# A change to a kernel

A Trainium2 kernel in raw Bass. Each change is traced through the code before it is run; then its result is given, and at the end why.

## The inputs

From the reference program:

~~~python
kernel_name = 'mk_perceiver_d1_seqx_r4_82c844'
~~~

The reference program's inputs, by name, type and shape:

~~~text
x: float32 [1, 256, 512]
ctx_2048: float32 [1, 4096, 512]
L0_xattn_Wq: float32 [512, 512]
L0_xattn_bq: float32 [512]
L0_xattn_Wkv: float32 [512, 1024]
L0_xattn_bkv: float32 [1024]
L0_xattn_Wp: float32 [512, 512]
L0_xattn_bp: float32 [512]
L0_attn_W_D_Q: float32 [512, 384]
L0_attn_W_U_Q: float32 [384, 2048]
L0_attn_W_Q_R: float32 [384, 1024]
L0_attn_W_D_KV: float32 [512, 128]
L0_attn_W_U_K: float32 [128, 2048]
L0_attn_W_K_R: float32 [512, 1024]
L0_attn_W_U_V: float32 [128, 2048]
L0_attn_W_O: float32 [2048, 512]
L0_ffn_w_gate: float32 [2048, 512]
L0_ffn_w_up: float32 [2048, 512]
L0_ffn_w_down: float32 [512, 2048]
~~~

## The kernel

This version passes the check below. Parts that the changes do not touch are left out, as marked.

~~~python
from contextlib import ExitStack
import math
import numpy as np
import concourse.bass as bass
# ... lines 5 to 10 stand in the diff
AX = mybir.AxisListType.X
P = 128
D = 512
N = 256
QT = N // P
M = 4096
KC = D // P
H, HD = 16, 32
G = 4
HG = H // G
TOK = 512
STEPS = M // TOK
SLOTS = 2 * HG
UNITS = H * QT
SCW = 1024
# ... lines 26 to 31 stand in the diff
DCQ, DCV = 384, 128
QC = DCQ // P
I = 2048
IB = I // P
def build(nc, x, ctxT, wkv, bkvT, wq, bq, wp, bp, wdq, wuq, wqr, wdkv, wuk, wkr, wuv, wo,
          wg, wu, wd, ident, identb, rotate, cosT, sinT, had, out):
    with ExitStack() as es:
        sk_dram = nc.dram_tensor("key_scales", [G, P, P], F32).ap()
        ARENA = 208896 // 4
# ... lines 41 to 47 stand in the diff
            if len(shape) == 2:
                ap = ap.rearrange("p (a b) -> p a b", a=shape[0])
            elif len(shape) == 3:
                ap = ap.rearrange("p (a b c) -> p a b c", a=shape[0], b=shape[1])
            return ap
        def place(nbytes):
            off = top[0]
            top[0] += (nbytes + 31) // 32 * 32
            assert top[0] <= ARENA * 4, top[0]
            return off
        o_ctx = place(4 * KC * M)
        o_v32 = place(4 * M)
        o_skb = place(3 * 4 * M // 2)
        o_sc = place(2 * 4 * M)
        o_p = place(2 * M)
        o_pt = place(2 * M)
        o_kt = place(2 * 2 * M)
        o_vi = place(2 * 2 * M)
        o_wkv = place(4 * 2 * KC * P)
        o_k32 = place(2 * 4 * TOK)
        o_kb = place(2 * 2 * TOK)
# ... lines 69 to 78 stand in the diff
        p_int = at(o_p, [M], BF16)
# ... lines 80 to 86 stand in the diff
        qT = at(o_qt, [G, N], BF16)
        o_all = at(o_oall, [QT, D])
        wq_sb = at(o_sc, [KC, D])
        x_sb = at(o_sc + 8192, [QT, D])
        xn = at(o_sc + 12288, [QT, D])
        xnT = at(o_sc + 16384, [KC, N])
        q32 = at(o_sc + 20480, [QT, D])
        bq_sb = at(o_sc + 24576, [D])
        qb = at(o_sc + 26624, [QT, D], BF16)
        id32 = small([P])
        idb = small([P], BF16)
        bkv_sb = small([2 * G])
        stats = small([QT, 6])
        mv = small([QT, 2])
        rstd = small([QT])
        qmax = small([QT * H])
# ... lines 103 to 108 stand in the diff
        vmax = small([STEPS])
        sv = small([G])
        vinv = small([G])
        smax = small([2, NCH])
        mfin = small([2])
        ebias = small([2])
        rsum = small([UNITS, 2])
        rtot = small([UNITS])
        rinv = small([UNITS])
        ps = es.enter_context(nc.psum_tensor("ps", [P, 8, 512], F32))
        def sem(name):
# ... lines 120 to 125 stand in the diff
        chain = sem("dve_chain")
        achain = sem("act_chain")
        s_std, s_xn, s_xnT, s_xnTe, s_q, s_qb, s_qT, s_qTe = (sem(n) for n in (
            "std_done", "xn_done", "xnT_psum", "xnT_sbuf", "q_psum", "qb_done", "qT_psum", "qT_sbuf"))
        s_var = sem("var_done")
        kmax, kscale, kinvs = sem("k_max"), sem("k_scale"), sem("k_inverse")
        kproj, kevac, kx, kxu, kbr, kbt, kbe = (sem(n) for n in (
            "k_projected", "k_evacuated", "k_turned", "k_scaled", "k_rounded", "k_back", "k_stored"))
        vscale, vunit, kunit = sem("v_scales"), sem("v_units"), sem("k_units")
        vproj, vevac, vabs, vint, vtr, vst = (sem(n) for n in (
            "v_projected", "v_evacuated", "v_absmax", "v_rounded", "v_turned", "v_stored"))
        skt, sktE = sem("sk_turned"), sem("sk_evacuated")
        scs, scu, mf, eb, ex, pr = (sem(n) for n in (
            "scores_psum", "scores_scaled", "max_done", "exp_bias", "exp_done", "p_rounded"))
        rt, ri = sem("sum_done"), sem("sum_inverse")
        tp, tdve, tact, pv, pvu = (sem(n) for n in (
            "p_turned", "pT_by_dve", "pT_by_act", "pv_psum", "pv_used"))
        off = o_ctx
        mla = {}
        for name, shape in (("dq", [KC, DCQ]), ("dkv", [KC, DCV]), ("kr", [KC, NH * DR]), ("qr", [QC, NH * DR]),
                            ("uk", [NH * DH]), ("uq", [QC, NH * DH]), ("uv", [NH * DH])):
            mla[name] = at(off, shape)
            off += 4 * int(np.prod(shape))
        assert off <= o_skb
        WCH = 2048
        wg32 = at(o_ctx + 8192, [KC, I])
        wu32 = at(o_ctx + 8192 + 32768, [KC, I])
        wgb = [at(o_ctx + o, [I], BF16) for o in (0, 4096, 8192, 12288)]
        wub = [at(o_ctx + o, [I], BF16) for o in (73728, 77824, 40960, 45056)]
        wdb = [at(o_ctx + 57344 + 4096 * k, [WCH], BF16) for k in range(4)]
        wd32 = [at(o_ctx + o, [WCH]) for o in (16384, 24576, 32768, 49152)]
        wp_sb = at(o_skb, [G, D])
        bp_sb = at(o_skb + 8192, [D])
        xr = at(o_skb + 10240, [QT, D])
        oTx = at(o_skb + 14336, [G, N])
        xn2 = at(o_skb + 18432, [QT, D])
        xnT2 = at(o_skb + 22528, [KC, N])
        qccT = at(o_skb + 26624, [4, N])
        cos_sb = at(o_skb + 30720, [N])
        sin_sb = at(o_skb + 31744, [N])
        wo_sb = at(o_skb, [NH, D])
        tt = [at(o_skb, [QT, I]), at(o_skb + 16384, [QT, I])]
        rest = o_skb + 32768
# ... lines 169 to 174 left out
        xi = at(rest + 11776, [QT, D], BF16)
        xiT = at(rest + 13824, [KC, N], BF16)
        sil = at(rest + 15872, [4, D])
# ... lines 178 to 181 left out
        assert rest + 24064 <= o_p and o_ctx + 73728 + 8192 <= o_skb
        qbT = at(o_p, [NH, N])
        v2 = at(o_p + 16384, [QT, NH * DH])
        kbT = at(o_p + 32768, [NH, N])
        qrT = at(o_p + 49152, [NH // 2, N])
        krT = at(o_p + 57344, [NH // 2, N])
# ... lines 188 to 202 left out
        ld_a = {n: sem("ld_w_" + n) for n in mla}
        ld_xr, ld_wp, ld_rope = sem("ld_xr"), sem("ld_wp"), sem("ld_rope")
        ld_wo, ld_g, ld_u = sem("ld_wo"), sem("ld_gate"), sem("ld_up")
        ld_d = [sem(f"ld_down{k}") for k in range(4)]
        oxt, oxe, wpp, oxp, x1s = (sem(n) for n in ("ox_turned", "ox_stored", "wp_scaled", "ox_projected", "x1_done"))
        pj, pja, pjd, rp, rpu = (sem(n) for n in ("job_done", "job_by_act", "job_by_dve", "rotated", "rope_done"))
        sc2, nb2, ex2, pn2, pt2, pe2, av2, as2, wo2 = (sem(n) for n in (
            "scores2", "bias2", "exp2", "p2_scaled", "p2_turned", "p2_stored", "av2", "av2_stored", "wo2_done"))
        ones_s, wgs, wum, gq = sem("ones_set"), sem("w_summed"), sem("w_mean"), sem("gate_up_rounded")
        xis, xit, xie, gp, ga, gd = (sem(n) for n in (
            "xi_done", "xi_turned", "xi_stored", "gate_up_psum", "silu_done", "gated"))
        wdclip, wdsc, wdr, wdch, tern = sem("down_clipped"), sem("down_scale"), sem("down_rounded"), sem("pool_chain"), sem("ternary_steps")
        fwp, bfd, bfp = sem("butterflies_by_pool"), sem("butterfly_steps"), sem("butterfly_steps_by_pool")
        fw, ut, ue, hp, ye, tis, tit, tie, dn, fin, st_out = (sem(n) for n in (
# ... lines 217 to 223 left out
        def butterflies(eng, t, cols, mark, done):
            for stage in range(4):
                src, dst = tt[stage % 2], tt[(stage + 1) % 2]
                a, b = (m[:, t, :].rearrange("p (n two m w) -> p n two m w", two=2, m=1 << stage, w=P)
                        for m in (src, dst))
                eng.tensor_tensor(b[:, :, 0, :, cols], a[:, :, 0, :, cols], a[:, :, 1, :, cols],
                                  ALU.add).then_inc(mark, 1)
                eng.tensor_tensor(b[:, :, 1, :, cols], a[:, :, 0, :, cols], a[:, :, 1, :, cols],
                                  ALU.subtract).then_inc(mark, 1)
                eng.wait_ge(mark, 8 * t + 2 * stage + 2)
            eng.sem_inc(done, 1)
        def pairs(dst, w, src, kc, blocks):
            return [(dst[:, b:b + 2, :], [(lambda k, m=m: w(k, m), src, kc) for m in (b, b + 1)])
                    for b in range(0, blocks, 2)]
        def jobs():
# ... lines 239 to 242 left out
            out = [(qccT[:, 0:2, :], [(lambda k, m=m: mla["dq"][:, k, m * P:(m + 1) * P], x_of, KC) for m in (0, 1)]),
                   (qccT[:, 2:4, :], [(lambda k: mla["dq"][:, k, 2 * P:3 * P], x_of, KC),
                                      (lambda k: mla["dkv"][:, k, :], x_of, KC)])]
            out += pairs(krT, col("kr"), x_of, KC, NH // 2)
# ... lines 247 to 255 left out
        JOBS = jobs()
        NJ = len(JOBS)
        KR0, QR0, UK0, UQ0, V0 = 2, 6, 10, 18, 26
        NROPE = NH // 2
        need_w = {0: ["dq"], 1: ["dkv"], KR0: ["kr"], QR0: ["qr"], UK0: ["uk"], UQ0: ["uq"], V0: ["uv"]}
        block = es.enter_context(nc.Block())
        SLOT0, SLOT_END = -SLOTS, UNITS + 3
        def tasks(s):
            g = (s + SLOTS) // SLOTS
            i = (s + SLOTS) % SLOTS
# ... lines 266 to 271 stand in the diff
            sp.dma_start(id32[:, :], ident).then_inc(ld_const, 16)
# ... lines 273 to 305 stand in the diff
                sp.dma_start(mla[name], src).then_inc(ld_a[name], 16)
            sp.wait_ge(pj, UQ0)
            sp.dma_start(wg32, wg).then_inc(ld_g, 16)
            sp.wait_ge(pj, NJ)
            sp.wait_ge(rpu, NROPE)
            sp.dma_start(wo_sb, wo).then_inc(ld_wo, 16)
            sp.dma_start(wu32, wu).then_inc(ld_u, 16)
            for k in range(4):
                sp.wait_ge(tern, 3 * (KC if k < 3 else KC + 2))
                sp.dma_start(wd32[k], wd[:, k]).then_inc(ld_d[k], 16)
            for t in range(QT):
                sp.wait_ge(fin, t + 1)
                sp.dma_start(out.rearrange("(t p) d -> t p d", p=P)[t], x1[:, t, :]).then_inc(st_out, 16)
            sp.wait_ge(st_out, 16 * QT)
# ... lines 320 to 323 left out
        def p_bank(u, q):
            return 5 if u >= UNITS - SLOTS and q % 2 else 4
        @block.tensor
        def _(pe):
            pe.wait_ge(ld_const, 48)
            read = {}
            def free(bank):
                if bank in read:
                    pe.wait_ge(*read[bank])
            def turn_latents():
                for t in range(QT):
                    pe.wait_ge(s_xn, t + 1)
                    for k in range(KC):
                        last = pe.transpose(ps[:, t, k * P:(k + 1) * P], xn[:, t, k * P:(k + 1) * P], id32[:, :])
                    last.then_inc(s_xnT, 1)
            def project_queries():
                pe.wait_ge(ld_wq, 16)
                pe.wait_ge(s_xnTe, QT)
                for t in range(QT):
                    for k in range(KC):
                        last = pe.matmul(ps[:, t, :], xnT[:, k, t * P:(t + 1) * P], wq_sb[:, k, :],
                                         start=(k == 0), stop=(k == KC - 1))
# ... lines 346 to 351 stand in the diff
                                            qb[:, t, g * P:(g + 1) * P], idb[:, :])
                last.then_inc(s_qT, 1)
            def project(g, t, ks):
                v, j = t // STEPS, t % STEPS
                n = g * 2 * STEPS + t
# ... lines 357 to 372 stand in the diff
                n = g * STEPS + j
                bank = turn_bank(n)
                pe.wait_ge(kevac, n + 1)
                free(bank)
                for b in range(4):
                    last = pe.transpose(ps[:, bank, b * P:(b + 1) * P], k32[:, n % 2, b * P:(b + 1) * P], id32[:, :])
                last.then_inc(kx, 1)
                read[bank] = (kxu, n + 1)
            def turn_back(g, j):
                if not 0 <= j < STEPS:
                    return
                free(6)
# ... lines 385 to 390 left out
                read[6] = (kbe, n + 1)
            def turn_scales(g, t):
                if t == STEPS + 3:
                    free(6)
                    pe.wait_ge(kxu, (g + 1) * STEPS)
                    pe.transpose(ps[:, 6, 0:P], skall[:, :], id32[:, :]).then_inc(skt, 1)
                    read[6] = (sktE, g + 1)
            def scores(u, c):
                h, t = u // QT, u % QT
                g, r = h // HG, 32 * (h % HG)
                n = u * NCH + c
# ... lines 402 to 405 left out
                elif n == 1:
                    free(3)
# ... lines 408 to 414 left out
            def turn_p(u, q):
                if q == 0:
                    pe.wait_ge(pr, u + 1)
                bank = p_bank(u, q)
                free(bank)
                for b in range(8):
                    last = pe.transpose(ps[:, bank, :].bitcast(BF16)[:, b * P:(b + 1) * P],
                                        p_int[:, (8 * q + b) * P:(8 * q + b + 1) * P], idb[:, :])
                last.then_inc(tp, 1)
                read[bank] = (tdve, u + 1) if q in BY_DVE else (tact, 3 * u + q)
            def values(u):
                h = u // QT
                g, r = h // HG, 32 * (h % HG)
                free(6)
                pe.wait_ge(tdve, u + 1)
                pe.wait_ge(tact, 3 * u + 3)
                pe.wait_ge(vst, NCH * (g + 1))
# ... lines 432 to 434 left out
                last.then_inc(pv, 1)
                read[6] = (pvu, u + 1)
            def turn_values(g, c):
                free(6)
                pe.wait_ge(vint, NCH * g + c + 1)
                for b in range(8):
                    last = pe.transpose(ps[:, 6, :].bitcast(BF16)[:, b * P:(b + 1) * P],
# ... lines 442 to 453 stand in the diff
                if 0 <= s - 3 < UNITS:
                    values(s - 3)
                if todo:
                    project(g, t0, [0])
                if late:
                    turn_p(s - 2, 0)
                if todo:
                    project(g, t0, [1])
                if now:
                    scores(s, 1)
                if todo:
                    project(g, t0, [2, 3])
# ... lines 466 to 469 left out
                if now and s % SLOTS < 2:
                    turn_values(s // SLOTS, 2 * (s % SLOTS))
                if todo:
                    turn_back(g, t0 - 2)
                    turn_scales(g, t0)
                if now:
                    scores(s, 2)
                if todo:
                    project(g, t1, [0])
# ... lines 479 to 485 stand in the diff
                if todo:
                    project(g, t1, [2, 3])
                if late:
                    turn_p(s - 2, 3)
                if s == SLOT0:
                    project_queries()
                if s == SLOT0 + 3:
                    turn_queries()
                if todo:
                    turn_back(g, t0 - 1)
                    turn_scales(g, t1)
                if now and s % SLOTS < 2:
                    turn_values(s // SLOTS, 2 * (s % SLOTS) + 1)
            for t in range(QT):
                pe.wait_ge(pvu, UNITS)
                for g in range(G):
                    last = pe.transpose(ps[:, t, g * P:(g + 1) * P], o_all[:, t, g * P:(g + 1) * P], id32[:, :])
                last.then_inc(oxt, 1)
            pe.wait_ge(wpp, G)
            for t in range(QT):
                pe.wait_ge(oxe, t + 1)
                for g in range(G):
                    last = pe.matmul(ps[:, 2 + t, :], oTx[:, g, t * P:(t + 1) * P], wp_sb[:, g, :],
                                     start=(g == 0), stop=(g == G - 1))
                last.then_inc(oxp, 1)
            for t in range(QT):
                pe.wait_ge(s_xn, QT + t + 1)
                for k in range(KC):
                    last = pe.transpose(ps[:, 4 + t, k * P:(k + 1) * P], xn2[:, t, k * P:(k + 1) * P], id32[:, :])
# ... lines 515 to 517 left out
            for n, (dst, products) in enumerate(JOBS):
# ... lines 519 to 526 left out
                for b, (lhs, rhs, kc) in enumerate(products):
# ... lines 528 to 532 left out
                if r is not None:
# ... lines 534 to 653 left out
        def _(dve):
            linked = [0]
            def link(ins):
                linked[0] += 1
                ins.then_inc(chain, 1)
                dve.wait_ge(chain, linked[0])
            def round_to(dst, src, mark):
                dve.tensor_scalar(dst, src, MAGIC, -MAGIC, ALU.add, ALU.add).then_inc(mark, 1)
            def layernorm(src, dst, n):
# ... lines 663 to 668 left out
                for t in range(QT):
                    dve.tensor_scalar(dst[:, t, :], src[:, t, :], mv[:, t, 0:1], rstd[:, t:t + 1],
                                      ALU.subtract, ALU.mult).then_inc(s_xn, 1)
# ... lines 672 to 690 left out
            def key_max(g, j):
# ... lines 692 to 697 left out
                dve.tensor_reduce(scale_place(j), turned_keys(n), AX, ALU.max,
                                  apply_absolute_value=True).then_inc(kmax, 1)
# ... lines 700 to 705 left out
            def key_inverse(g, j):
# ... lines 707 to 709 left out
                dve.reciprocal(kinv[:, :].rearrange("p (t h) -> p t h", t=4), scale_place(j)).then_inc(kinvs, 1)
            def key_units(g, j):
# ... lines 712 to 715 left out
                dve.tensor_tensor(k32[:, n % 2, :].rearrange("p (a d) -> p a d", d=HD), turned_keys(n),
                                  kinv[:, :].unsqueeze(2).broadcast_to([P, H, HD]), ALU.mult).then_inc(kxu, 1)
            def max_values(g, j):
# ... lines 719 to 721 left out
                link(dve.tensor_reduce(vmax[:, j:j + 1], v32[:, j * TOK:(j + 1) * TOK], AX, ALU.max,
                                       apply_absolute_value=True))
                if j == STEPS - 1:
                    link(dve.tensor_reduce(sv[:, g:g + 1], vmax[:, :], AX, ALU.max))
                    link(dve.tensor_scalar(sv[:, g:g + 1], sv[:, g:g + 1], 1.0 / 127.0, 1e-8, ALU.mult, ALU.max))
                    dve.reciprocal(vinv[:, g:g + 1], sv[:, g:g + 1]).then_inc(vscale, 1)
            def scale_scores(u, c):
                h, n = u // QT, u * NCH + c
# ... lines 730 to 737 left out
                dve.tensor_tensor_reduce(
                    sc[:, u % 2, c * SCW:(c + 1) * SCW],
                    ps[:, 2 * (n % 2):2 * (n % 2) + 2, :].rearrange("p a b -> p (a b)"),
                    skb[:, half % 3, a:a + SCW], 1.0, -3.0e38, ALU.mult, ALU.max,
                    smax[:, u % 2, c:c + 1]).then_inc(scu, 1)
            def score_max(u):
                dve.wait_ge(scu, (u + 1) * NCH)
                dve.tensor_reduce(mfin[:, u % 2:u % 2 + 1], smax[:, u % 2, :], AX, ALU.max).then_inc(mf, 1)
            def exp_bias(u):
# ... lines 747 to 750 left out
                dve.tensor_scalar(ebias[:, u % 2:u % 2 + 1], mfin[:, u % 2:u % 2 + 1], nsq[:, i:i + 1], LN255,
                                  ALU.mult, ALU.add).then_inc(eb, 1)
            def exp_sum(u):
                dve.tensor_tensor(rtot[:, u:u + 1], rsum[:, u, 0:1], rsum[:, u, 1:2], ALU.add).then_inc(rt, 1)
            def out_scale(u):
                dve.wait_ge(rt, u + 1)
                dve.reciprocal(rinv[:, u:u + 1], rtot[:, u:u + 1]).then_inc(ri, 1)
# ... lines 758 to 764 left out
                dve.wait_ge(tp, n + 1)
                if u:
                    dve.wait_ge(pv, u)
                dve.tensor_copy(pT[:, 8 * q:8 * q + 8, :].rearrange("p a b -> p (a b)").bitcast(I32),
                                ps[:, p_bank(u, q), :].bitcast(I32)).then_inc(tdve, 1)
            def store_out(u):
                h, t = u // QT, u % QT
                dve.wait_ge(ri, u + 1)
# ... lines 773 to 785 stand in the diff
                key_scale(g, t0 - 1)
                if 0 <= s - 3 < UNITS:
                    store_out(s - 3)
                if late:
                    store_pT(s - 2, 0)
                key_inverse(g, t0 - 1)
                if now:
# ... lines 793 to 798 stand in the diff
                if now:
                    scale_scores(s, 3)
                key_scale(g, t0)
                if now:
                    score_max(s)
                key_inverse(g, t0)
# ... lines 805 to 810 stand in the diff
                    out_scale(s - 1)
                max_values(g, t0 - STEPS)
                if t0 == 2 * STEPS - 2:
                    max_values(g, STEPS - 1)
                if s == SLOT0 + 2:
                    round_queries()
            dve.wait_ge(ld_wp, 32)
            dve.wait_ge(ld_xr, 16)
            for g in range(G):
                dve.tensor_scalar(wp_sb[:, g, :], wp_sb[:, g, :], sv[:, g:g + 1], None, ALU.mult).then_inc(wpp, 1)
            for t in range(QT):
                link(dve.tensor_tensor(xr[:, t, :], xr[:, t, :], bp_sb, ALU.add))
            for t in range(QT):
                dve.wait_ge(oxp, t + 1)
                link(dve.tensor_tensor(x1[:, t, :], ps[:, 2 + t, :], xr[:, t, :], ALU.add))
            layernorm(x1, xn2, 1)
            dve.memset(ones, 1.0).then_inc(ones_s, 1)
            def rope(r):
                raw = rope_raw(r)
                dve.wait_ge(rp, r + 1)
                link(dve.tensor_tensor(rtmp, ps[:, 6 + r % 2, :].rearrange("p (a b) -> p a b", a=2),
                                       sin_sb.unsqueeze(1).broadcast_to([P, 2, N]), ALU.mult))
                link(dve.tensor_tensor(raw, raw, cos_sb.unsqueeze(1).broadcast_to([P, 2, N]), ALU.mult))
                link(dve.tensor_tensor(raw, raw, rtmp, ALU.add))
                dve.sem_inc(rpu, 1)
            for n in range(NJ):
                dst, products = JOBS[n]
                if n % 2:
                    dve.wait_ge(pj, n + 1)
                    if len(products) == 2:
                        dve.tensor_copy(dst, ps[:, n % 6, :].rearrange("p (a b) -> p a b", a=2)).then_inc(pjd, 1)
                    else:
                        dve.tensor_copy(dst, ps[:, n % 6, :]).then_inc(pjd, 1)
                if n == UQ0 - 1:
                    dve.wait_ge(ld_rope, 48)
                if rope_after(n) is not None:
                    rope(rope_after(n))
            def ternary(i):
                c, step = i // 3, i % 3
                a, k = c // KC, c % KC
# ... lines 851 to 855 left out
                if step == 0:
                    dve.tensor_scalar(w, w, winv[:, a:a + 1], MAGIC, ALU.mult, ALU.add).then_inc(tern, 1)
                elif step == 1:
# ... lines 859 to 861 left out
            def mean_of(a, total):
                link(dve.tensor_scalar(wmean[:, a:a + 1], total, 1.0 / (I * D), EPS, ALU.mult, ALU.max))
                link(dve.reciprocal(winv[:, a:a + 1], wmean[:, a:a + 1]))
            for i in range(NH + 3):
                h = i - 1
                if 0 <= h < NH:
                    dve.wait_ge(ex2, h + 1)
                    link(dve.reciprocal(sum2[:, h % 2, :], sum2[:, h % 2, :]))
                    for t in range(QT):
                        ins = dve.tensor_scalar(e2[:, h % 2, t, :], e2[:, h % 2, t, :], sum2[:, h % 2, t:t + 1],
                                                None, ALU.mult)
                    ins.then_inc(pn2, 1)
                if i < NH:
# ... lines 875 to 879 left out
                    dve.tensor_scalar(nmax2[:, i % 2, :], nmax2[:, i % 2, :], -DH ** -0.5, None,
                                      ALU.mult).then_inc(nb2, 1)
# ... lines 882 to 907 left out
            for t in range(QT):
                ins = dve.tensor_tensor(x1[:, t, :], x1[:, t, :], ps[:, 6 + t, :], ALU.add)
# ... lines 910 to 912 left out
            for t in range(QT):
                ins = dve.tensor_reduce(amax[:, t:t + 1], xn3[:, t, :], AX, ALU.max, apply_absolute_value=True)
            link(ins)
            scales_of(slice(0, QT))
            for t in range(QT):
                ins = to_units(xn3[:, t, :], t)
# ... lines 919 to 921 left out
            for a in range(2):
                ins = dve.tensor_scalar(deq[:, a, :], amax[:, :], wmean[:, a:a + 1], None, ALU.mult)
            link(ins)
            dve.sem_inc(wum, 1)
            def gated(n):
                t, c = n // 4, n % 4
                dve.wait_ge(ga, n + 1)
                dve.scalar_tensor_tensor(tt[0][:, t, c * 512:(c + 1) * 512], ps[:, 4 + n % 4, :],
                                         deq[:, 1, t:t + 1], sil[:, n % 4, :], ALU.mult, ALU.mult).then_inc(gd, 1)
# ... lines 931 to 935 left out
            for t in range(QT):
# ... lines 937 to 940 left out
                for half in range(2):
                    part = slice(half * I // 2, (half + 1) * I // 2)
                    clip(ti[:, t, part], y_sb[:, t, part]).then_inc(tis, 1)
                link(dve.tensor_scalar(deq[:, 2, t:t + 1], amax[:, t:t + 1], wmean[:, 2:3], None, ALU.mult))
            for t in range(QT):
                dve.wait_ge(dn, t + 1)
                dve.scalar_tensor_tensor(x1[:, t, :], ps[:, 2 + t, :], deq[:, 2, t:t + 1], x1[:, t, :],
                                         ALU.mult, ALU.add).then_inc(fin, 1)
        @block.gpsimd
        def _(pool):
            def round_keys(g, j):
# ... lines 952 to 956 left out
                pool.tensor_scalar(k, k, 1.0, MAGIC, ALU.mult, ALU.add).then_inc(kunit, 1)
# ... lines 958 to 960 left out
                pool.tensor_scalar(kb[:, n % 2, :], k, 1.0, -MAGIC, ALU.mult, ALU.add).then_inc(kbr, 1)
            def round_values(g, c):
                n = NCH * g + c
                v = v32[:, c * SCW:(c + 1) * SCW]
                pool.wait_ge(vscale, g + 1)
                pool.tensor_scalar(v, v, vinv[:, g:g + 1], MAGIC, ALU.mult, ALU.add).then_inc(vunit, 1)
                pool.wait_ge(vunit, n + 1)
                if n >= 2:
                    pool.wait_ge(vtr, n - 1)
                pool.tensor_scalar(vb[:, c % 2, :], v, 1.0, -MAGIC, ALU.mult, ALU.add).then_inc(vint, 1)
            for s in range(SLOT0, SLOT_END):
                todo = tasks(s)
                if 0 <= s < UNITS and s % SLOTS == 0:
                    for c in range(3):
                        round_values(s // SLOTS, c)
                if todo:
                    round_keys(todo[0][0], todo[0][1] - 1)
                    round_keys(todo[0][0], todo[0][1])
                if 0 <= s < UNITS and s % SLOTS == 0:
                    round_values(s // SLOTS, 3)
            pool.wait_ge(wdsc, 1)
            for k in range(5):
                if k < 4:
                    pool.tensor_scalar(wd32[k], wd32[k], winv[:, 2:3], MAGIC, ALU.mult, ALU.add).then_inc(wdch, 1)
                if k:
                    pool.wait_ge(wdclip, k)
                    pool.wait_ge(tern, 3 * (KC + (3 if k < 3 else 4)))
                    pool.tensor_scalar(wdb[k - 1], wd32[k - 1], 1.0, -MAGIC, ALU.mult, ALU.add).then_inc(wdr, 1)
            for t in range(QT):
                pool.wait_ge(gd, 4 * t + 4)
                butterflies(pool, t, slice(BF, P), bfp, fwp)
        @block.scalar
        def _(act):
# ... lines 994 to 996 left out
            def store_latents():
                for t in range(QT):
                    act.wait_ge(s_xnT, t + 1)
                    act.activation(xnT[:, :, t * P:(t + 1) * P], ps[:, t, :].rearrange("p (k a) -> p k a", k=KC),
                                   ACT.Copy).then_inc(s_xnTe, 1)
            def store_queries():
                act.wait_ge(s_qT, 1)
                act.activation(qT.rearrange("p g (t a) -> p g t a", t=QT),
                               ps[:, 2, :].bitcast(BF16).rearrange("p (t g a) -> p g t a", t=QT, g=G),
                               ACT.Copy).then_inc(s_qTe, 1)
            def store_projection(g, t):
                j = t % STEPS
                n = g * STEPS + j
                bank = proj_bank(g * 2 * STEPS + t)
                if t < STEPS:
                    act.wait_ge(kproj, n + 1)
# ... lines 1013 to 1024 stand in the diff
                    act.wait_ge(kbt, g * STEPS + t - 1)
                    if g >= 2 and t == 2:
                        act.wait_ge(scs, NCH * SLOTS * (g - 1))
                    act.activation(kT[:, g % 2, (t - 2) * TOK:(t - 1) * TOK],
                                   ps[:, 6, :].bitcast(BF16)[:, 0:TOK], ACT.Copy).then_inc(kbe, 1)
                if t == STEPS + 3:
                    act.wait_ge(skt, g + 1)
                    if g:
                        act.wait_ge(st_sk, 16 * g)
                    act.activation(skT[:, :], ps[:, 6, 0:P], ACT.Copy).then_inc(sktE, 1)
            def exponentials(u, half):
                i = (u % QT) * H + u // QT
                act.wait_ge(eb, u + 1)
                part = sc[:, u % 2, half * (M // 2):(half + 1) * (M // 2)]
                act.activation(part, part, ACT.Exp, bias=ebias[:, u % 2:u % 2 + 1],
                               scale=sq[:, i:i + 1], accum_out=rsum[:, u, half:half + 1]).then_inc(ex, 1)
            def store_pT(u, q):
                act.wait_ge(tp, 4 * u + q + 1)
                if u:
                    act.wait_ge(pv, u)
                act.activation(pT[:, 8 * q:8 * q + 8, :].rearrange("p a b -> p (a b)"),
                               ps[:, p_bank(u, q), :].bitcast(BF16), ACT.Copy).then_inc(tact, 1)
            def store_values(g, c):
                act.wait_ge(vtr, NCH * g + c + 1)
                if g >= 2 and c == 0:
# ... lines 1050 to 1058 stand in the diff
                    exponentials(s - 1, 0)
                if todo:
                    store_projection(*todo[0])
                if late:
                    store_pT(s - 2, 1)
                if s == SLOT0:
                    store_latents()
                if 0 <= s - 1 < UNITS:
                    exponentials(s - 1, 1)
                if now and s % SLOTS < 2:
                    store_values(s // SLOTS, 2 * (s % SLOTS))
                if todo:
# ... lines 1071 to 1076 stand in the diff
                    store_pT(s - 2, 3)
                if s == SLOT0 + 3:
                    store_queries()
                if todo:
                    store_keys(*todo[1])
                if now and s % SLOTS < 2:
                    store_values(s // SLOTS, 2 * (s % SLOTS) + 1)
            act.wait_ge(scu, UNITS * NCH)
# ... lines 1085 to 1092 left out
            for t in range(QT):
                act.wait_ge(oxt, t + 1)
                act.activation(oTx[:, :, t * P:(t + 1) * P], ps[:, t, :].rearrange("p (k a) -> p k a", k=G),
                               ACT.Copy).then_inc(oxe, 1)
            std(1)
            for t in range(QT):
                act.wait_ge(s_xnT, QT + t + 1)
                act.activation(xnT2[:, :, t * P:(t + 1) * P], ps[:, 4 + t, :].rearrange("p (k a) -> p k a", k=KC),
                               ACT.Copy).then_inc(s_xnTe, 1)
# ... lines 1102 to 1105 left out
            for n in range(0, NJ, 2):
                dst, products = JOBS[n]
                act.wait_ge(pj, n + 1)
                if len(products) == 2:
                    act.activation(dst, ps[:, n % 6, :].rearrange("p (a b) -> p a b", a=2), ACT.Copy).then_inc(pja, 1)
                else:
                    act.activation(dst, ps[:, n % 6, :], ACT.Copy).then_inc(pja, 1)
# ... lines 1113 to 1115 left out
            for i in range(NH + 1):
                if i < NH:
# ... lines 1118 to 1120 left out
                    for t in range(QT):
                        ins = act.activation(e2[:, i % 2, t, :], ps[:, i % 2, t * N:(t + 1) * N], ACT.Exp,
                                             bias=nmax2[:, i % 2, t:t + 1], scale=DH ** -0.5,
                                             accum_out=sum2[:, i % 2, t:t + 1])
                    ins.then_inc(ex2, 1)
                h = i - 1
                if h >= 0:
# ... lines 1128 to 1130 left out
                    act.activation(pT2[:, h % 2, :, :], ps[:, 2 + h % 2, :].rearrange("p (a b) -> p a b", a=QT),
                                   ACT.Copy).then_inc(pe2, 1)
                if i < 2:
                    abs_sum(wg32[:, 2 + i, :], 2 + i)
                elif 3 <= i < 7:
                    act.wait_ge(ld_u, 16)
                    abs_sum(wu32[:, i - 3, :], KC + i - 3)
# ... lines 1138 to 1141 left out
            for t in range(QT):
                act.wait_ge(xit, t + 1)
                act.activation(xiT[:, :, t * P:(t + 1) * P],
                               ps[:, 4 + t, :].bitcast(BF16)[:, 0:D].rearrange("p (k a) -> p k a", k=KC),
                               ACT.Copy).then_inc(xie, 1)
            act.wait_ge(wum, 1)
            for n in range(QT * 4):
# ... lines 1149 to 1151 left out
                act.activation(sil[:, n % 4, :], ps[:, n % 4, :], ACT.Silu,
                               scale=deq[:, 0, n // 4:n // 4 + 1]).then_inc(ga, 1)
            def store_y(n):
                act.wait_ge(hp, n + 1)
                act.activation(y_sb[:, n // 4, (n % 4) * 512:(n % 4 + 1) * 512], ps[:, 6 + n % 2, :], ACT.Copy,
                               scale=I ** -0.5).then_inc(ye, 1)
            for n in range(8):
# ... lines 1159 to 1161 left out
                act.activation(uT[:, n % 2, :, :], ps[:, 4 + n % 2, :].rearrange("p (a b) -> p a b", a=4),
                               ACT.Copy).then_inc(ue, 1)
# ... lines 1164 to 1166 left out
            for t in range(QT):
                for half in range(2):
                    act.wait_ge(tit, 2 * t + half + 1)
                    act.activation(tiT[:, 8 * half:8 * half + 8, t * P:(t + 1) * P],
                                   ps[:, half, :].bitcast(BF16).rearrange("p (a b) -> p a b", a=8),
                                   ACT.Copy).then_inc(tie, 1)
# ... lines 1173 to 1189 left out
def kernel(x, ctx_2048, L0_xattn_Wq, L0_xattn_bq, L0_xattn_Wkv, L0_xattn_bkv, L0_xattn_Wp, L0_xattn_bp,
# ... lines 1191 to 1199 left out
    wkv = np.asarray(L0_xattn_Wkv).reshape(KC, P, 2, G, P).transpose(1, 3, 2, 0, 4)
    arrays = dict(
        x=np.asarray(x)[0], ctxT=np.ascontiguousarray(np.asarray(ctx_2048)[0].T),
        wkv=np.ascontiguousarray(wkv), bkvT=np.ascontiguousarray(np.asarray(L0_xattn_bkv).reshape(2 * G, P).T),
# ... lines 1204 to 1211 left out
    ins, fed = {}, {}
    for name, a in arrays.items():
        a = np.ascontiguousarray(a)
        fed["in_" + name] = a
        ins[name] = nc.dram_tensor("in_" + name, a.shape, mybir.dt.from_np(a.dtype), kind="ExternalInput").ap()
# ... lines 1217 to 1220 left out
~~~

## The check

Each version is built for the chip and then run in the instruction-level simulator with its race detector on. The run must end, and the outputs must be finite and agree with the reference within bounds. A version can fail by a data race, a semaphore race, a deadlock, NaN or inf, wrong values, a read of memory that it has not written, or a refusal by the build. The simulator fills memory that was never written with NaN and refuses most reads of bytes that still belong to an earlier tile.

## Change 1, to the kernel above

~~~diff
--- before.py
+++ after.py
@@ -5,6 +5,7 @@
 from concourse import mybir
 F32 = mybir.dt.float32
 BF16 = mybir.dt.bfloat16
+F16 = mybir.dt.float16
 I32 = mybir.dt.int32
 ALU = mybir.AluOpType
 ACT = mybir.ActivationFunctionType
@@ -26,6 +27,8 @@
 NCH = M // SCW
 MAGIC = 12582912.0
 EPS = 1e-5
+F16_TOP = 16384.0
+TINY = 1e-30
 LN255 = math.log(255.0)
 BY_DVE = (0,)
 NH, DH, DR = 16, 128, 64
@@ -41,7 +44,7 @@
         arena = es.enter_context(nc.sbuf_tensor("arena", [P, ARENA], F32))
         top = [0]
         def at(off, shape, dt=F32):
-            n = int(np.prod(shape)) * (2 if dt == BF16 else 4)
+            n = int(np.prod(shape)) * (2 if dt in (BF16, F16) else 4)
             ap = arena[:, off // 4:(off + n) // 4]
             if dt != F32:
                 ap = ap.bitcast(dt)
@@ -69,10 +72,13 @@
         o_vb = place(2 * 2 * SCW)
         o_qt = place(2 * G * N)
         o_oall = place(4 * QT * D)
+        EXTENTS = 2 + STEPS + 2 * (G - 1)
         def small(shape, dt=F32, name=[0]):
             name[0] += 1
             return es.enter_context(nc.sbuf_tensor(f"small{name[0]}", [P] + shape, dt))
-        ctx_sb = at(o_ctx, [KC, M])
+        ctx16 = [at(o_ctx, [KC, M], F16), at(o_ctx + 2 * KC * M, [KC, M], F16)]
+        stage = [at(o, [KC, TOK]) for o in (o_skb, o_skb + 8192, o_skb + 16384, o_p, o_pt)]
+        wstage = [at(o_vb, [KC, P]), at(o_vb + 4 * D, [KC, P])]
         v32 = at(o_v32, [M])
         skb = at(o_skb, [3, M // 2])
         sc = at(o_sc, [2, M])
@@ -80,7 +86,7 @@
         pT = at(o_pt, [32, P], BF16)
         kT = at(o_kt, [2, M], BF16)
         vI = at(o_vi, [2, 32, P], BF16)
-        wkv_sb = at(o_wkv, [2, KC, P])
+        w16 = [[at(o_wkv + 1024 * (2 * v + part), [KC, P], F16) for part in range(2)] for v in range(2)]
         k32 = at(o_k32, [2, TOK])
         kb = at(o_kb, [2, TOK], BF16)
         vb = at(o_vb, [2, SCW], BF16)
@@ -103,6 +109,10 @@
         sq = small([QT * H])
         nsq = small([QT * H])
         qinv = small([QT * H])
+        xmax = small([EXTENTS])
+        xunit = small([EXTENTS])
+        xscale = small([EXTENTS])
+        unscale = small([2 * 2, STEPS])
         skall = small([P])
         skT = small([P])
         kinv = small([H])
@@ -120,6 +130,8 @@
             return es.enter_context(nc.semaphore(name))
         ld_ctx = [sem(f"ld_ctx{j}") for j in range(STEPS)]
         ld_wkv = [sem("ld_wk"), sem("ld_wv")]
+        xm, xr_, xs, xhi, xlo = (sem(n) for n in (
+            "absmax_done", "absmax_spread", "split_scale", "high_parts", "low_parts"))
         ld_x, ld_wq, ld_const, ld_bq = sem("ld_x"), sem("ld_wq"), sem("ld_const"), sem("ld_bq")
         ld_skb = [sem(f"ld_skb{b}") for b in range(3)]
         st_sk = sem("st_sk")
@@ -266,6 +278,22 @@
             return [(g, 2 * i), (g, 2 * i + 1)] if g < G else []
         def skb_half(h, half):
             return 2 * h + half
+        def weights_extent(g, v):
+            return v if g == 0 else STEPS + 2 * g + v
+        def ctx_extent(j):
+            return 2 + j
+        def extent(e):
+            if 2 <= e < 2 + STEPS:
+                tok = slice((e - 2) * TOK, (e - 1) * TOK)
+                return stage[(e - 2) % len(stage)], [part[:, :, tok] for part in ctx16]
+            return wstage[e % 2], w16[e % 2]
+        def weights_due(s):
+            g, i = (s + SLOTS) // SLOTS, (s + SLOTS) % SLOTS
+            if i == SLOTS // 2 - 2 and 1 <= g < G:
+                return weights_extent(g, 1)
+            if i == SLOTS - 2 and g + 1 < G:
+                return weights_extent(g + 1, 0)
+            return None
         @block.sync
         def _(sp):
             sp.dma_start(x_sb, x.rearrange("(t p) d -> p t d", p=P)).then_inc(ld_x, 16)
@@ -273,33 +301,40 @@
             sp.dma_start(idb[:, :], identb).then_inc(ld_const, 16)
             sp.dma_start(bkv_sb[:, :], bkvT).then_inc(ld_const, 16)
             sp.dma_start(bq_sb, bq.partition_broadcast(P)).then_inc(ld_bq, 16)
-            sp.dma_start(wkv_sb[:, 0], wkv[:, 0, 0]).then_inc(ld_wkv[0], 16)
+            for v in range(2):
+                sp.dma_start(wstage[v], wkv[:, 0, v]).then_inc(ld_wkv[v], 16)
             for j in range(STEPS):
                 if j == 1:
                     sp.dma_start(wq_sb, wq).then_inc(ld_wq, 16)
-                sp.dma_start(ctx_sb[:, :, j * TOK:(j + 1) * TOK],
+                if j >= len(stage):
+                    sp.wait_ge(xlo, ctx_extent(j - len(stage)) + 1)
+                sp.dma_start(stage[j % len(stage)],
                              ctxT.rearrange("(k p) t -> p k t", p=P)[:, :, j * TOK:(j + 1) * TOK]
                              ).then_inc(ld_ctx[j], 16)
-            sp.dma_start(wkv_sb[:, 1], wkv[:, 0, 1]).then_inc(ld_wkv[1], 16)
             for g in range(G):
                 if g + 1 < G:
                     sp.wait_ge(kproj, STEPS * (g + 1))
-                    sp.dma_start(wkv_sb[:, 0], wkv[:, g + 1, 0]).then_inc(ld_wkv[0], 16)
+                    if g:
+                        sp.wait_ge(vtr, NCH * g)
+                    sp.dma_start(wstage[0], wkv[:, g + 1, 0]).then_inc(ld_wkv[0], 16)
                 sp.wait_ge(sktE, g + 1)
                 sp.dma_start(sk_dram[g], skT[:, :]).then_inc(st_sk, 16)
                 sp.wait_ge(st_sk, 16 * (g + 1))
                 for hh in range(HG):
                     for half in range(2):
                         n = skb_half(HG * g + hh, half)
+                        if n == 0:
+                            sp.wait_ge(xlo, ctx_extent(STEPS))
                         if n >= 3:
                             h3, f3 = (n - 3) // 2, (n - 3) % 2
                             sp.wait_ge(scu, NCH * (2 * h3 + 1) + 2 * f3 + 2)
                         src = sk_dram[g].rearrange("(h t) p -> h (t p)", h=HG)[
                             hh:hh + 1, half * (M // 2):(half + 1) * (M // 2)]
                         sp.dma_start(skb[:, n % 3], src.partition_broadcast(P)).then_inc(ld_skb[n % 3], 16)
-                    if hh == 0 and g + 1 < G:
+                    if hh == 1 and g + 1 < G:
                         sp.wait_ge(vproj, STEPS * (g + 1))
-                        sp.dma_start(wkv_sb[:, 1], wkv[:, g + 1, 1]).then_inc(ld_wkv[1], 16)
+                        sp.wait_ge(vtr, NCH * (g + 1))
+                        sp.dma_start(wstage[1], wkv[:, g + 1, 1]).then_inc(ld_wkv[1], 16)
             sp.wait_ge(vproj, STEPS * G)
             sp.wait_ge(vint, NCH * G)
             for name, src in (("dq", wdq), ("dkv", wdkv), ("kr", wkr), ("qr", wqr), ("uk", wuk), ("uq", wuq), ("uv", wuv)):
@@ -346,6 +381,7 @@
                     last.then_inc(s_q, 1)
             def turn_queries():
                 pe.wait_ge(s_qb, QT)
+                pe.wait_ge(xs, ctx_extent(STEPS))
                 for t in range(QT):
                     for g in range(G):
                         last = pe.transpose(ps[:, 2, :].bitcast(BF16)[:, (t * G + g) * P:(t * G + g + 1) * P],
@@ -357,16 +393,35 @@
                 bank = proj_bank(n)
                 if ks[0] == 0:
                     if g == 0 and not v:
-                        pe.wait_ge(ld_ctx[j], 16)
-                    if j == 0:
-                        pe.wait_ge(ld_wkv[v], 16 * (g + 1))
+                        pe.wait_ge(xlo, ctx_extent(j) + 1)
+                    if j == 0 and g:
+                        pe.wait_ge(xlo, weights_extent(g, v) + 1)
                     free(bank)
+                tok = slice(j * TOK, (j + 1) * TOK)
                 for k in ks:
-                    last = pe.matmul(ps[:, bank, :], wkv_sb[:, v, k, :],
-                                     ctx_sb[:, k, j * TOK:(j + 1) * TOK], start=(k == 0), stop=(k == KC - 1))
+                    for i, (wpart, cpart) in enumerate(((0, 0), (0, 1), (1, 0))):
+                        last = pe.matmul(ps[:, bank, :], w16[v][wpart][:, k, :], ctx16[cpart][:, k, tok],
+                                         start=(k == 0 and i == 0), stop=(k == KC - 1 and i == 2))
                 if ks[-1] == KC - 1:
                     last.then_inc(vproj if v else kproj, 1)
                     read[bank] = (vevac if v else kevac, g * STEPS + j + 1)
+            def spread_max(e):
+                if e is None or e > 1 and e >= EXTENTS:
+                    return
+                pe.wait_ge(xm, e + 1)
+                if e < 2 + STEPS:
+                    if e >= 2:
+                        pe.wait_ge(xs, e - 1)
+                    dst = ps[:, 2, (e % 2) * P:(e % 2 + 1) * P]
+                else:
+                    free(6)
+                    dst = ps[:, 6, 0:P]
+                    read[6] = (xs, e + 1)
+                pe.matmul(dst, xmax[:, e:e + 1].broadcast_to([P, P]), id32[:, :], start=True,
+                          stop=True).then_inc(xr_, 1)
+            def spread_ctx(j):
+                if j < STEPS:
+                    spread_max(ctx_extent(j))
             def turn_keys(g, j):
                 if not 0 <= j < STEPS:
                     return
@@ -442,12 +497,16 @@
                                         vb[:, c % 2, b * P:(b + 1) * P], idb[:, :])
                 last.then_inc(vtr, 1)
                 read[6] = (vst, NCH * g + c + 1)
+            for e in (0, 1, ctx_extent(0)):
+                spread_max(e)
             for s in range(SLOT0, SLOT_END):
                 todo = tasks(s)
                 now = 0 <= s < UNITS
                 late = 0 <= s - 2 < UNITS
                 if todo:
                     (g, t0), (_, t1) = todo
+                    if g == 0:
+                        spread_ctx(t1)
                     turn_keys(g, t0 - 1)
                 if now:
                     scores(s, 0)
@@ -479,7 +538,10 @@
                 if late:
                     turn_p(s - 2, 2)
                 if todo:
+                    if g == 0:
+                        spread_ctx(t1 + 1)
                     turn_keys(g, t0)
+                    spread_max(weights_due(s - 1))
                     project(g, t1, [1])
                 if now:
                     scores(s, 3)
@@ -773,13 +835,54 @@
                 dve.wait_ge(pv, u + 1)
                 dve.tensor_scalar(o_all[:, t, h * HD:(h + 1) * HD], ps[:, 6, 0:HD], rinv[:, u:u + 1], None,
                                   ALU.mult).then_inc(pvu, 1)
+            def absmax(e):
+                if 2 <= e < 2 + STEPS:
+                    dve.wait_ge(ld_ctx[e - 2], 16)
+                elif e < 2:
+                    dve.wait_ge(ld_wkv[e], 16)
+                else:
+                    dve.wait_ge(ld_wkv[e % 2], 16 * ((e - STEPS) // 2 + 1))
+                dve.tensor_reduce(xmax[:, e:e + 1], extent(e)[0].rearrange("p a b -> p (a b)"), AX, ALU.max,
+                                  apply_absolute_value=True).then_inc(xm, 1)
+            def split_scale(e):
+                src = ps[:, 2, (e % 2) * P:(e % 2 + 1) * P] if e < 2 + STEPS else ps[:, 6, 0:P]
+                dve.wait_ge(xr_, e + 1)
+                link(dve.tensor_reduce(xunit[:, e:e + 1], src, AX, ALU.max))
+                link(dve.tensor_scalar(xunit[:, e:e + 1], xunit[:, e:e + 1], TINY, 1.0 / F16_TOP, ALU.max, ALU.mult))
+                ins = dve.reciprocal(xscale[:, e:e + 1], xunit[:, e:e + 1])
+                if 2 <= e < 2 + STEPS:
+                    ins = dve.tensor_scalar(unscale[:, 0:2, e - 2], xunit[:, 0:2], xunit[:, e:e + 1], None, ALU.mult)
+                elif e >= 2:
+                    row = (e - STEPS) % 4
+                    ins = dve.tensor_scalar(unscale[:, row, :], xunit[:, 2:2 + STEPS], xunit[:, e:e + 1], None, ALU.mult)
+                ins.then_inc(xs, 1)
+            def low_part(e):
+                src, (high, low) = extent(e)
+                dve.wait_ge(xhi, e + 1)
+                dve.scalar_tensor_tensor(low, src, xscale[:, e:e + 1], high, ALU.mult, ALU.subtract).then_inc(xlo, 1)
+            def split_ctx(j):
+                if j < STEPS:
+                    split_scale(ctx_extent(j))
+                    if j + 1 < STEPS:
+                        absmax(ctx_extent(j + 1))
+                    low_part(ctx_extent(j))
+            absmax(0)
+            absmax(1)
             dve.wait_ge(ld_x, 16)
             layernorm(x_sb, xn, 0)
+            absmax(ctx_extent(0))
+            split_scale(0)
+            split_scale(1)
+            low_part(0)
+            split_ctx(0)
+            low_part(1)
             for s in range(SLOT0, SLOT_END):
                 todo = tasks(s)
                 now = 0 <= s < UNITS
                 late = 0 <= s - 2 < UNITS
                 g, t0 = todo[0] if todo else (0, 99)
+                if todo and g == 0:
+                    split_ctx(t0 + 1)
                 key_max(g, t0 - 1)
                 if now:
                     scale_scores(s, 0)
@@ -793,6 +896,10 @@
                     scale_scores(s, 1)
                 key_units(g, t0 - 1)
                 max_values(g, t0 - 1 - STEPS)
+                if todo and g == 0:
+                    split_ctx(t0 + 2)
+                if weights_due(s - 1) is not None:
+                    split_scale(weights_due(s - 1))
                 if now:
                     scale_scores(s, 2)
                 key_max(g, t0)
@@ -805,6 +912,10 @@
                 if now:
                     exp_bias(s)
                 key_units(g, t0)
+                if weights_due(s - 1) is not None:
+                    low_part(weights_due(s - 1))
+                if weights_due(s) is not None:
+                    absmax(weights_due(s))
                 if 0 <= s - 1 < UNITS:
                     round_p(s - 1)
                     exp_sum(s - 1)
@@ -1013,12 +1124,13 @@
                     if n >= 2:
                         act.wait_ge(kbr, n - 1)
                     act.activation(k32[:, n % 2, :], ps[:, bank, :], ACT.Identity,
-                                   bias=bkv_sb[:, g:g + 1]).then_inc(kevac, 1)
+                                   scale=unscale[:, 2 * (g % 2), j:j + 1], bias=bkv_sb[:, g:g + 1]).then_inc(kevac, 1)
                 else:
                     act.wait_ge(vproj, n + 1)
                     if g and j == 0:
                         act.wait_ge(vint, NCH * g)
                     act.activation(v32[:, j * TOK:(j + 1) * TOK], ps[:, bank, :], ACT.Identity,
+                                   scale=unscale[:, 2 * (g % 2) + 1, j:j + 1],
                                    bias=bkv_sb[:, G + g:G + g + 1]).then_inc(vevac, 1)
             def store_keys(g, t):
                 if 2 <= t <= STEPS + 1:
@@ -1050,9 +1162,20 @@
                     act.wait_ge(pv, SLOTS * (g - 1))
                 act.activation(vI[:, g % 2, 8 * c:8 * c + 8, :].rearrange("p a b -> p (a b)"),
                                ps[:, 6, :].bitcast(BF16), ACT.Copy).then_inc(vst, 1)
+            def high_part(e):
+                src, (high, low) = extent(e)
+                act.wait_ge(xs, e + 1)
+                act.activation(high, src, ACT.Copy, scale=xscale[:, e:e + 1]).then_inc(xhi, 1)
+            def high_ctx(j):
+                if j < STEPS:
+                    high_part(ctx_extent(j))
             std(0)
+            for e in (0, 1, ctx_extent(0)):
+                high_part(e)
             for s in range(SLOT0, SLOT_END):
                 todo = tasks(s)
+                if todo and todo[0][0] == 0:
+                    high_ctx(todo[1][1])
                 now = 0 <= s < UNITS
                 late = 0 <= s - 2 < UNITS
                 if 0 <= s - 1 < UNITS:
@@ -1071,6 +1194,10 @@
                     store_keys(*todo[0])
                 if late:
                     store_pT(s - 2, 2)
+                if weights_due(s - 1) is not None:
+                    high_part(weights_due(s - 1))
+                if todo and todo[0][0] == 0:
+                    high_ctx(todo[1][1] + 1)
                 if todo:
                     store_projection(*todo[1])
                 if late:
~~~

### Trace

1. The hunks, in order.
- F16, F16_TOP, TINY; `at` sizes F16 at 2 bytes.
- ctx32 becomes two fp16 halves `ctx16`; `stage` has five 8192-byte buffers on skb, o_p and o_pt; `wstage` has two 2048-byte buffers on vb; `w16` replaces `wkv_sb`.
- Smalls: xmax, xunit, xscale, unscale. Semaphores: xm, xr_, xs, xhi, xlo.
- Extent helpers and `weights_due`.
- SP: staged loads, waits on xlo, vtr and kproj; the second weight load moves to hh == 1.
- PE: three fp16 products per k; `spread_max` into bank 2 (halves by e % 2) or bank 6; `turn_queries` waits on xs.
- DVE: `absmax`, `split_scale`, `low_part`. ACT: `high_part`, and `unscale` as scale of the evacuations.

2. Space. ctx16 takes 2 * 2 * 4 * 4096 = 65536 bytes, equal to the old fp32 area. The w16 offsets 0, 1024, 2048, 3072 fill o_wkv's 4096. Three stages end at o_skb + 24576, skb's exact size; o_p and o_pt hold 8192 each. The two wstage end at o_vb + 4096, vb's size. The smalls grow by 3 * 64 + 128 = 320 bytes. The named smalls come to roughly 3.2 KiB before that, and with about 212,800 bytes usable beside the arena's 208896, about 3,900 bytes are available, so about 3552 fits.

3. Extent numbers. Weights of g = 0 are 0 and 1, context 2 to 9, and g = 1 to 3 gives 10 to 15; EXTENTS = 16. For e = 10, `16 * ((e - STEPS) // 2 + 1)` is 32, the second load of ld_wkv[0]. For e = 15 it is 64. Rows (e - 8) % 4 are 2, 3, 0, 1, 2, 3, matching `2 * (g % 2)` plus v.

4. Does the odd order of `low_part` break the xlo counts? DVE does low 0, low 2, low 1. Projection j = 0 waits for xlo 3, which requires all three. j = 1 waits for 4, the low part of extent 3. The counts are sound. xhi is raised in order 0, 1, 2, so low 2 waits for 3 and low 1 for 2.

5. Can a stage be overwritten early? Load j = 5 reuses stage[0] after xlo 3, when absmax, high and low of extent 2 are done; j = 7 waits for 5. The first skb load waits for xlo 10, all context low parts. DVE and ACT write p_int and pT only in later slots. Closed.

6. Does vb collide with wstage? Group 1's K weights load after kproj 8; absmax runs at s = -2, scale and low part at s = -1. Pool writes vb at s = 0 after vscale 1, which DVE raises later in slot -1 than that low part. The low part waited for ACT through xhi. V weights load after vtr 4, reached in slot 1; n = 3's skb load ahead of it needs scu 6, also slot 1; absmax(11) stands at the end of slot 2. The next K load waits for kproj 16 and vtr 4. The last, g = 3, follows the same periods. No cycle and no overlap.

7. Are w16 and unscale reused early? high_part(10) follows all eight K evacuations of group 0 on ACT; high_part(11) follows its V evacuations. Rows alternate by g. PE waits for xlo before multiplying, so unscale, written before the low part, reaches ACT through kproj or vproj.

8. Does the mid-slot spread deadlock? In slot -8, spread(3) needs xm 4 and xs 2, both from the prologue. spread(4) comes before `turn_keys(g, t0)`, while ACT's high_ctx(2) follows store_latents. For spread(11) at s = 3, PE needs bank 6's old reader, the earlier ACT `store_keys` in that slot; high_part comes after it. DVE has already done key_units(t0 - 1). It advances.

9. Numbers and operands. The high part reaches about 16384, below fp16's limit; the low part restores the remainder and only low times low is dropped, near 2^-22. TINY keeps the reciprocal finite. The matmul of a broadcast xmax with identity gives xmax[n] in every row. Copy with a per-partition scale fits the affine form in the Trainium skill's ScalarE page.

10. Bank 2. `dst = ps[:, 2, (e % 2) * P:(e % 2 + 1) * P]` puts both halves in one 2 KiB bank, all four quadrants. The guard is `pe.wait_ge(xs, e - 1)` for e >= 2. Is the read of e - 1 over when PE writes e? For e >= 3, PE also waits for xm e + 1, and absmax(e) stands after split_scale(e - 1) inside `split_ctx`. Those are ordered.

11. The prologue differs. DVE issues absmax 0, 1, 2 and only then split_scale(0), split_scale(1). spread(2) needs xm 3, already there, and xs 1. xs becomes 1 at the reciprocal closing split_scale(0). PE then writes columns 0-127 of bank 2, while DVE's next instruction, the reduce of split_scale(1), needs only xr_ 2 and reads columns 128-255 of the same bank. Nothing orders the two. Likewise spread(1) waits only for xm 2 while split_scale(0) waits only for xr_ 1; there the long layernorm separates them only in time.

12. Do disjoint columns save it? The Trainium skill's PSUM page says a TensorE write and a VectorE read of one bank and quadrant collide even at disjoint columns, and that guards must go by bank. The printed lines elsewhere give each producer a whole bank through `free(bank)`. The bytes themselves never overlap: spread(2) overwrites half 0 after its reader, so only the bank rule is broken.

13. Ranking: staging, weight reuse, counts and numerics close. What remains is the unordered pair on bank 2, started by the same xs increment and so likely to overlap in time. The expected first failure is a PSUM bank conflict in the prologue; a check that compares only bytes would let the version through.

Verdict before the run: it fails with a data race (chance of passing: 48 in 100).

### Result

The version failed with a data race.

~~~text
PsumBankConflict: PSUM bank conflict (core 0): DVE READ(ps) and the earlier PE WRITE(ps) both use PSUM bank 2, partitions 0-31, and nothing orders them: the earlier instruction is PE instruction #2 and engine DVE is only synchronized with PE instructions through #1.
Prior Instruction I-196 :  PE Matmult wait:S[absmax_done]>=2 out=[dt.float32@ps_set+1152:[[4096, 128], [1, 128]]] in=[dt.float32@small1_set:[[128, 128], [1, 128]], dt.float32@small11_set+1:[[16, 128], [0, 128]]] start_tensor_calc=True stop_tensor_calc=True tile_size=(128, 128) tile_position=(0, 0)  update:S[absmax_spread]++1
Current Instruction I-5225 : DVE TensorReduce wait:S[absmax_spread]>=1 out=[dt.float32@small12_set:[[16, 128], [1, 1]]] in=[dt.float32@ps_set+1024:[[4096, 128], [1, 128]]] op=AluOpType.max axis=AxisListType.X  update:S[dve_chain]++1
~~~

## Trying a fix

Step 11 found this: PE instruction #2 is `spread(1)`, writing from ps+1152; DVE's `split_scale(0)` reads from ps+1024, after `absmax_spread` 1 only. A repair can make each spread wait for every earlier reduce of bank 2, which also orders `spread(2)` after `split_scale(1)`.

~~~diff
--- before.py
+++ after.py
@@ -411,6 +411,6 @@
                 pe.wait_ge(xm, e + 1)
                 if e < 2 + STEPS:
-                    if e >= 2:
-                        pe.wait_ge(xs, e - 1)
+                    if e:
+                        pe.wait_ge(xs, e)
                     dst = ps[:, 2, (e % 2) * P:(e % 2 + 1) * P]
                 else:
~~~

With `xs` at e, every earlier `split_scale` has read bank 2, so spreads and reduces alternate. No cycle appears: `split_scale(e - 1)` needs only spread e - 1, and the prologue layernorm needs nothing from PE. From e = 3 the wait is already implied by `xm`. No space or increment changes. The remaining risk is a fault hidden behind this early stop, in bank 6, the staging reuse or left-out lines, so passing is likely but not certain. Chance of passing: 77 in 100.

The patched version passed the check.

The pass confirms that `pe.wait_ge(xs, e)` cures the reported conflict and orders `spread(2)` after `split_scale(1)`; the patched version was not run on a chip. Only the waits at e = 1 and e = 2 add order, since later ones are already implied by `xm`. Given up is the overlap of those two matmuls with the preceding reduces; both halves of bank 2 stay in use. No other printed place needs the same mend.

## Why change 1 failed

The rule that decides the case is that PSUM accesses of two engines to one bank and quadrant must be ordered, even where the columns are disjoint; the message applies it, and the Trainium skill's PSUM page states it. Before the change there was no `spread_max` and no `split_scale`, so the prologue had neither access.

On a chip the skill's page says overlapping accesses raise PSUM_COLLISION and mostly return wrong data to the reader. For the reported pair the layernorm before `split_scale(0)` likely keeps them apart in time. The same code leaves `spread_max(2)` against `split_scale(1)` unordered and close in time; not run on a chip.

The trace in hindsight. The forecast was right, and step 11 decided it. The pair reported is the one it put second, `spread(1)` against `split_scale(0)`; its first pair, `spread(2)` against `split_scale(1)`, is equally unordered in the code but is not named by the message. Step 13 "the unordered pair on bank 2, started by the same xs increment": there are two unordered pairs on bank 2, and the reported one waits on no `xs` increment. Step 1 "ctx32": the removed name is `ctx_sb`. The result settles what step 13 left open, since for PSUM accesses of two engines the checker goes by bank and quadrant and not by bytes. Step 2's small-tensor total covers only the printed declarations; the unprinted lines could hold more. Step 12 says that the printed lines elsewhere guard each bank through `free(bank)`; `turn_latents`, `project_queries` and `turn_queries` call no `free` and rest on other waits.

To carry over. When a change splits one PSUM bank between successive matmul outputs read by another engine, check that each write is ordered after the previous read of the same bank and quadrant, directly or through another wait, including the first trips that a guard such as `e >= 2` skips or counts one short.
